# A change to a kernel

A Trainium2 kernel in Tile for eight cores. Each change is traced through the code before it is run; then its result is given, and at the end why.

## The inputs

From the reference program:

~~~python
kernel_name = 'mk_seq_postln_d1_jaxref_r8_668b85'
~~~

The reference program's inputs, by name, type and shape, before any split over the cores:

~~~text
L0_attn_x: bfloat16 [1, 2048, 128]
L0_attn_q_proj_weight: bfloat16 [128, 128]
L0_attn_k_proj_weight: bfloat16 [128, 128]
L0_attn_v_proj_weight: bfloat16 [128, 128]
L0_attn_o_proj_weight: bfloat16 [128, 128]
L0_ffn_ln1_w: bfloat16 [128]
L0_ffn_ln1_b: bfloat16 [128]
L0_ffn_w_qkv: bfloat16 [128, 384]
L0_ffn_w_proj: bfloat16 [128, 128]
L0_ffn_ln2_w: bfloat16 [128]
L0_ffn_ln2_b: bfloat16 [128]
L0_ffn_gate_w: bfloat16 [128, 8]
L0_ffn_gate_b: bfloat16 [8]
L0_ffn_w1: bfloat16 [8, 128, 512]
L0_ffn_w2: bfloat16 [8, 512, 128]
~~~

## The kernel

This version passes the check below.

~~~python
import numpy as np
import ml_dtypes
from concourse import mybir
import concourse.bass as bass
AF = mybir.ActivationFunctionType
ALU = mybir.AluOpType
F32 = mybir.dt.float32
F16 = mybir.dt.float16
BF = mybir.dt.bfloat16
U32 = mybir.dt.uint32
G8 = [list(range(8))]
SCALE = float(1.0 / np.sqrt(8.0))
EPS = 1e-5
SHIFT2 = 40.0
def input_shard_spec():
    return {}
def _tables():
    inv = 1.0 / 10000.0 ** (np.arange(0, 8, 2, dtype=np.float32) / 8)
    ang = np.arange(2048, dtype=np.float32)[:, None] * inv.astype(np.float32)
    cos, sin = np.cos(ang), np.sin(ang)
    p = np.arange(128)
    d = p % 8
    C = cos[:, d // 2].T
    S = sin[:, d // 2].T * np.where(d % 2 == 0, -1.0, 1.0)[:, None]
    CS = np.stack([C, S], 1).reshape(128, 2, 16, 16, 8)
    CS = np.ascontiguousarray(CS.transpose(2, 0, 1, 4, 3)).reshape(4, 4, 128, 2, 128)
    CS = np.ascontiguousarray(CS.transpose(0, 2, 3, 1, 4)).reshape(4, 128, 2, 512).astype(np.float16)
    hm = (p[:, None] // 8 == np.arange(16)[None, :]).astype(np.float32)
    r, pp = p[:, None] // 16, p[:, None] % 16
    ii = np.arange(16)[None, :]
    dm = np.stack([np.where(8 * pp + r <= 8 * ii + c, 3e38, 0.0) for c in range(8)], 1)
    kk = np.arange(128)[None, :]
    cau = (128 * np.arange(8)[:, None] + 8 * (kk % 16) + kk // 16)[None] - 8 * p[:, None, None]
    ipm = np.zeros((128, 256), np.float32)
    ipm[p, p] = 1.0
    ipm[p, 128 + (p ^ 1)] = 1.0
    return CS, hm, dm.astype(ml_dtypes.bfloat16), ipm.astype(ml_dtypes.bfloat16), cau.astype(np.float16)
def kernel(tc, ins, outs):
    nc = tc.nc
    CS, hm, dm, ipm, cau = _tables()
    d_cs = nc.inline_tensor(CS, name="tab_cs")
    d_hm = nc.inline_tensor(hm, name="tab_hm")
    d_dm = nc.inline_tensor(np.ascontiguousarray(dm), name="tab_dm")
    d_id = nc.inline_tensor(np.eye(128, dtype=np.float32), name="tab_id")
    d_ip = nc.inline_tensor(ipm, name="tab_ip")
    d_cau = nc.inline_tensor(np.ascontiguousarray(cau), name="tab_cau")
    d_io = nc.inline_tensor(np.tile(np.arange(8, dtype=np.float32), (128, 1)), name="tab_iota")
    LO, HI = float(2.0 ** -120), float(2.0 ** 100)
    x = ins["L0_attn_x"]
    out = outs[0]
    with (
        tc.sbuf_pool(name="const", bufs=1) as cp,
        tc.sbuf_pool(name="pp", bufs=6) as ppool,
        tc.sbuf_pool(name="wk", bufs=2) as wk,
        tc.psum_pool(name="sc", bufs=2) as scp,
        tc.psum_pool(name="acc", bufs=1) as accp,
        tc.psum_pool(name="ms", bufs=2) as msp,
    ):
        head = tc.manual_schedule(engines={mybir.EngineType.PE, mybir.EngineType.Activation, mybir.EngineType.DVE})
        head.__enter__()
        pid = nc.vector.partition_id()
        xn = cp.tile([128, 2, 1024], BF, name="xn")
        xv = x[0].rearrange("(t p r) d -> p t (r d)", t=2, p=128, r=8)
        wq = cp.tile([128, 4, 128], BF, name="wq")
        ip = cp.tile([128, 256], BF, name="ip")
        idf = cp.tile([128, 128], F32, name="idf")
        cs = cp.tile([128, 2, 2048], F16, name="cs")
        hmt = cp.tile([128, 16], F32, name="hmt")
        dma = cp.tile([128, 8, 16], BF, name="dma")
        iot = cp.tile([128, 8], F32, name="iot")
        idb = ip[:, 0:128]
        def wld(eng, n, k):
            eng.dma_start(out=wq[:, n, :], in_=ins[f"L0_attn_{k}_proj_weight"][:, :])
        nc.sync.dma_start(out=xn[:, 0, :], in_=xv[:, 0, :])
        nc.scalar.dma_start(out=ip[:], in_=d_ip[:])
        wld(nc.sync, 1, "k")
        nc.scalar.dma_start(out=hmt[:], in_=d_hm[:])
        wld(nc.sync, 0, "q")
        nc.sync.dma_start(out=cs[:, :, 0:512], in_=d_cs[:][0])
        nc.sync.dma_start(out=cs[:, :, 512:1024], in_=d_cs[:][1])
        wld(nc.sync, 2, "v")
        nc.sync.dma_start(out=xn[:, 1, :], in_=xv[:, 1, :])
        nc.sync.dma_start(out=dma[:], in_=d_dm[:])
        nc.sync.dma_start(out=cs[:, :, 1024:1536], in_=d_cs[:][2])
        nc.sync.dma_start(out=cs[:, :, 1536:2048], in_=d_cs[:][3])
        wld(nc.sync, 3, "o")
        nc.sync.dma_start(out=idf[:], in_=d_id[:])
        wqkv = cp.tile([128, 384], BF, name="wqkv")
        nc.sync.dma_start(out=wqkv[:], in_=ins["L0_ffn_w_qkv"][:, :])
        wpr = cp.tile([128, 128], BF, name="wpr")
        nc.sync.dma_start(out=wpr[:], in_=ins["L0_ffn_w_proj"][:, :])
        lnb = cp.tile([128, 4], BF, name="lnb")
        for n, k in enumerate(("ln1_w", "ln1_b", "ln2_w", "ln2_b")):
            nc.sync.dma_start(out=lnb[:, n:n + 1], in_=ins[f"L0_ffn_{k}"][:].rearrange("(p o) -> p o", o=1))
        gwb = cp.tile([128, 8], BF, name="gwb")
        nc.sync.dma_start(out=gwb[:], in_=ins["L0_ffn_gate_w"][:, :])
        gbb = cp.tile([1, 8], BF, name="gbb")
        nc.sync.dma_start(out=gbb[:], in_=ins["L0_ffn_gate_b"][:].rearrange("(o e) -> o e", o=1))
        nc.sync.dma_start(out=iot[:], in_=d_io[:])
        w1 = cp.tile([128, 8, 512], BF, name="w1")
        nc.sync.dma_start(out=w1[:], in_=ins["L0_ffn_w1"][:, :, :].rearrange("e d h -> d e h"))
        w2 = cp.tile([128, 4, 8, 128], BF, name="w2")
        for c in range(4):
            nc.sync.dma_start(out=w2[:, c, :, :], in_=ins["L0_ffn_w2"][:, 128 * c:128 * c + 128, :].rearrange("e p d -> p e d"))
        mh = cp.tile([128, 2], F32, name="mh")
        nc.vector.memset(mh[:], -0.5)
        one1 = cp.tile([1, 128], F32, name="one1")
        nc.vector.memset(one1[:], 1.0)
        v1 = cp.tile([128, 16, 16, 9], F16, name="v1")
        nc.gpsimd.memset(v1[:, :, :, 8:9], 1.0)
        dP = [cp.tile([128, 16, 128], BF, name=f"dP{k}") for k in range(8)]
        for k in range(1, 8):
            nc.gpsimd.memset(dP[k][:, :, 0:16 * k], 0.0)
        pays = []
        for t in range(2):
            pay = cp.tile([128, 272], F16, name=f"pay{t}")
            nc.gpsimd.memset(pay[:, 128:272].rearrange("p (h e) -> p h e", e=9)[:, :, 8:9], 1.0)
            pays.append(pay)
        rxs = [cp.tile([128, 8, 272], F16, name=f"rx{t}") for t in range(2)]
        ros = [cp.tile([128, 8, 128], BF, name=f"ro{t}") for t in range(2)]
        recs = cp.tile([128, 4, 16], F32, name="recs")
        xT = cp.tile([128, 2, 8, 8, 16], BF, name="xT")
        xTf = xT[:].rearrange("p t k r q -> p (t k r q)")
        k1 = cp.tile([128, 2048], F16, name="k1")
        wT = cp.tile([128, 6, 128], BF, name="wT")
        qbd1 = cp.tile([128, 2, 16, 128], F16, name="qbd1")
        qbd2 = cp.tile([128, 2, 16, 128], F16, name="qbd2")
        hmx = cp.tile([128, 16, 128], F16, name="hmx")
        dmt = cp.tile([128, 16], BF, name="dmt")
        xoT = cp.tile([128, 2, 128], BF, name="xoT")
        WQ, WQS, WK, WKS, WV, WO = range(6)
        def tr_w(specs, cpy=None, pool=msp, tag="ms"):
            ps = pool.tile([128, 2, 128], BF, name="ps_w", tag=tag)
            for n, (src, sw, dst) in enumerate(specs):
                nc.tensor.transpose(ps[:, n, :], wq[:, src, :], ip[:, 128 * sw:128 * sw + 128])
            d0 = specs[0][2]
            (cpy or nc.vector.tensor_copy)(wT[:, d0:d0 + len(specs), :], ps[:, 0:len(specs), :])
        def half_x(t, hf, cpy):
            ps = msp.tile([128, 4, 128], BF, name="ps_x", tag="ms")
            for r in range(4):
                nc.tensor.transpose(ps[:, r, :], xn[:, t, 512 * hf + 128 * r:512 * hf + 128 * r + 128], idb)
            cpy(xT[:, t, :, 4 * hf:4 * hf + 4, :].rearrange("p k r q -> p r k q"), ps[:].rearrange("p r (k q) -> p r k q", q=16))
        def kmm(kb0, nb, pool, tag):
            n = 128 * nb
            ps = pool.tile([128, 2, 256], F32, name="ps_k", tag=tag)
            for w in range(2):
                nc.tensor.matmul(ps[:, w, 0:n], wT[:, (WK, WKS)[w], :], xTf[:, 128 * kb0:128 * kb0 + n], start=True, stop=True)
            return ps
        def kmul(kb0, nb, ps):
            n = 128 * nb
            t1 = wk.tile([128, 2, 256], F16, name="rt1", tag="rt1", bufs=3)
            nc.vector.tensor_tensor(t1[:, :, 0:n], ps[:, :, 0:n], cs[:, :, 128 * kb0:128 * kb0 + n], op=ALU.mult)
            return t1
        def kadd(kb0, nb, t1, eng):
            n = 128 * nb
            eng.tensor_tensor(k1[:, 128 * kb0:128 * kb0 + n], t1[:, 0, 0:n], t1[:, 1, 0:n], op=ALU.add)
        def kpart(kb0, nb, pool, tag, add=None):
            kadd(kb0, nb, kmul(kb0, nb, kmm(kb0, nb, pool, tag)), add or nc.vector)
        def chunk_v(ch, cpy=None):
            ps = msp.tile([128, 4, 128], F32, name="ps_v", tag="ms")
            for b in range(4):
                o = 512 * ch + 128 * b
                nc.tensor.matmul(ps[:, b, :], xTf[:, o:o + 128], wT[:, WV, :], start=True, stop=True)
            (cpy or nc.vector.tensor_copy)(v1[:, 4 * ch:4 * ch + 4, :, 0:8], ps[:].rearrange("p b (h e) -> p b h e", e=8))
        def bd(dst, src, h0=0, h1=16, eng=None):
            (eng or nc.vector).tensor_tensor(dst[:, h0:h1, :], hmx[:, h0:h1, :], src.unsqueeze(1).to_broadcast([128, h1 - h0, 128]), op=ALU.mult)
        def q_x(t):
            nc.vector.tensor_copy(xoT[:, t, :].rearrange("p (k q) -> p k q", q=16), xT[:, t, :, bass.ds(pid, 1), :].rearrange("p k o q -> p k (o q)"))
        def q_mm(t):
            ps = msp.tile([128, 2, 128], F32, name="ps_q", tag="ms")
            for w in range(2):
                nc.tensor.matmul(ps[:, w, :], wT[:, (WQ, WQS)[w], :], xoT[:, t, :], start=True, stop=True)
            return ps
        def q_mul(t, ps):
            tq = cs[:, :, 1024 * t:1024 * t + 1024].rearrange("p w (k r q) -> p w k r q", k=8, r=8)
            t1 = wk.tile([128, 2, 128], F16, name="qt", tag="qt")
            nc.vector.tensor_tensor(t1[:].rearrange("p w (k q) -> p w k q", q=16), ps[:].rearrange("p w (k q) -> p w k q", q=16), tq[:, :, :, bass.ds(pid, 1), :].rearrange("p w k o q -> p w k (o q)"), op=ALU.mult)
            return t1
        def q_add(t1):
            q1 = wk.tile([128, 128], F16, name="q1", tag="q1")
            nc.vector.tensor_tensor(q1[:], t1[:, 0, :], t1[:, 1, :], op=ALU.add)
            return q1
        pend = []
        def flush(k=0):
            while len(pend) > k:
                pend.pop(0)()
        LAG = 2
        def group(kT, vfn, qbd, t, h0, nh, acc, first, last, i0=0, diag=False, bias=0.0, nm=None):
            n = 128 - i0
            hb = nh // 2
            ps = scp.tile([128, 2, 512], F32, name="ps_s", tag="sc")
            for b in range(2):
                hs = slice(h0 + b * hb, h0 + (b + 1) * hb)
                if nm is not None:
                    nc.tensor.matmul(ps[:, b, 0:hb * n], one16[:], nm[:, hs, i0:128], start=True, stop=False)
                if nm is not None and diag:
                    nc.tensor.matmul(ps[:, b, 0:hb * n], idb, dmn[:, 0:hb, 0:n], start=False, stop=False)
                nc.tensor.matmul(ps[:, b, 0:hb * n], kT, qbd[:, t, hs, i0:128], start=nm is None, stop=True)
            if diag:
                P = dP[i0 // 16][:, h0:h0 + nh, :]
            else:
                P = ppool.tile([128, 8, 128], BF, name="P", tag="P")
            nc.scalar.activation(P[:, 0:nh, i0:128].rearrange("p (b j) n -> p b j n", b=2), ps[:, :, 0:hb * n].rearrange("p b (j n) -> p b j n", j=hb), AF.Exp, scale=SCALE, bias=bias)
            if diag:
                pv = P[:, 0:nh, i0:i0 + 16]
                nc.vector.tensor_tensor(pv, pv, dmt[:].unsqueeze(1).to_broadcast([128, nh, 16]), op=ALU.min)
            def do_pv():
                for j in range(nh):
                    nc.tensor.matmul(acc[:, h0 + j, :], P[:, j, :], vfn(h0 + j), start=first and h0 + j == 0, stop=last, skip_group_check=True)
            pend.append(do_pv)
            flush(LAG)
        def rstd(src, dst):
            nc.gpsimd.tensor_tensor(dst, src, mh[:, 0:src.shape[1]], op=ALU.pow)
        def ln_stats(y):
            st = wk.tile([128, 6], F32, name="st", tag="st")
            nc.vector.bn_stats(st[:], y)
            mv = wk.tile([128, 2], F32, name="mv", tag="mv")
            nc.vector.bn_aggr(mv[:], st[:])
            return mv
        x1s = [cp.tile([128, 128], F32, name=f"x1_{t}") for t in range(2)]
        def normalise(acc, ri):
            rec = recs[:, ri, :]
            nc.vector.reciprocal(rec, acc[:, :, 8])
            att = wk.tile([128, 16, 8], F16, name="att", tag="att")
            nc.vector.tensor_tensor(att[:], acc[:, :, 0:8], rec.unsqueeze(2).to_broadcast([128, 16, 8]), op=ALU.mult)
            return att
        idh = cp.tile([128, 128], F16, name="idh")
        nc.gpsimd.tensor_copy(idh[:], idb[:])
        lnf = cp.tile([128, 4], F32, name="lnf")
        gwf = cp.tile([128, 8], F32, name="gwf")
        gbf = cp.tile([1, 8], F32, name="gbf")
        def proj(att, w, res, name):
            ps = msp.tile([128, 128], F16, name="ps_at", tag="ms")
            nc.tensor.transpose(ps[:], att[:].rearrange("p h e -> p (h e)"), idh[:])
            aT = wk.tile([128, 128], F16, name="aT", tag="aT")
            nc.vector.tensor_copy(aT[:], ps[:])
            yield
            py = msp.tile([128, 128], F32, name="ps_y", tag="ms")
            nc.tensor.matmul(py[:], aT[:], w, start=True, stop=True)
            y = wk.tile([128, 128], F32, name=name, tag=name)
            nc.vector.tensor_tensor(y[:], py[:], res, op=ALU.add)
            yield
            return y
        def fin1(t, acc):
            att = normalise(acc, t)
            yield
            y = yield from proj(att, wT[:, WO, :], xn[:, t, bass.ds(pid * 128, 128)], "y1")
            mv = ln_stats(y[:])
            tt = wk.tile([128, 2], F32, name="tt", tag="tt")
            nc.vector.tensor_scalar(tt[:, 0:1], mv[:, 1:2], EPS, None, op0=ALU.add)
            rt = wk.tile([128, 1], F32, name="rt", tag="rt")
            nc.vector.reciprocal(rt[:], tt[:, 0:1])
            nc.vector.tensor_scalar(tt[:, 1:2], mv[:, 1:2], rt[:], EPS, op0=ALU.mult, op1=ALU.add)
            rr = wk.tile([128, 2], F32, name="rr", tag="rr")
            rstd(tt[:], rr[:])
            yield
            x1 = x1s[t]
            nc.vector.tensor_scalar(x1[:], y[:], mv[:, 0:1], rr[:, 0:1], op0=ALU.subtract, op1=ALU.mult)
            z = wk.tile([128, 128], F32, name="z", tag="z")
            nc.vector.tensor_scalar(z[:], x1[:], rr[:, 1:2], None, op0=ALU.mult)
            yield
            pz = msp.tile([128, 128], F32, name="ps_z", tag="ms")
            nc.tensor.transpose(pz[:], z[:], idf[:])
            xf = wk.tile([128, 128], F32, name="xf", tag="xf")
            nc.vector.tensor_scalar(xf[:], pz[:], lnf[:, 0:1], lnf[:, 1:2], op0=ALU.mult, op1=ALU.add)
            xh = wk.tile([128, 2, 128], F16, name="xh", tag="xh")
            nc.vector.tensor_copy(xh[:, 0, :], xf[:])
            nc.vector.tensor_tensor(xh[:, 1, :], xf[:], xh[:, 0, :], op=ALU.subtract)
            yield
            yield
            pay = pays[t]
            pk = msp.tile([128, 128], F32, name="ps_k2", tag="ms")
            for q in range(2):
                nc.tensor.matmul(pk[:], wqkv[:, 128:256], xh[:, q, :], start=q == 0, stop=q == 1)
            nc.vector.tensor_copy(pay[:, 0:128], pk[:])
            yield
            pv = msp.tile([128, 128], F32, name="ps_v2", tag="ms")
            for q in range(2):
                nc.tensor.matmul(pv[:], xh[:, q, :], wqkv[:, 256:384], start=q == 0, stop=q == 1)
            nc.vector.tensor_copy(pay[:, 128:272].rearrange("p (h e) -> p h e", e=9)[:, :, 0:8], pv[:].rearrange("p (h e) -> p h e", e=8))
            yield
            with tc.collective(replica_groups=G8, shared_outs=[rxs[t][:]], sems=1) as cc:
                (r,) = cc.sems
                cc.remote_dma_broadcast_einops(rxs[t][:], pay[:], remote_sem=r, repeat="R p f -> S p R f")
                cc.wait_inc(r, 16, acquire=[rxs[t][:]])
            pq = msp.tile([128, 128], F32, name="ps_q2", tag="ms")
            for q in range(2):
                nc.tensor.matmul(pq[:], wqkv[:, 0:128], xh[:, q, :], start=q == 0, stop=q == 1)
            q2 = wk.tile([128, 128], F16, name="q2", tag="q2")
            nc.vector.tensor_copy(q2[:], pq[:])
            yield
            bd(qbd2[:, t], q2[:], 0, 8)
            yield
            bd(qbd2[:, t], q2[:], 8, 16)
            yield
        bads = cp.tile([128, 2], F16, name="bads")
        rxb = cp.tile([128, 8, 2], F16, name="rxb")
        ones1 = cp.tile([128, 1], F16, name="ones1")
        nc.vector.memset(ones1[:], 1.0)
        def flag():
            f0 = wk.tile([128, 64], F32, name="f0", tag="f0")
            rv = recs[:].rearrange("p a h -> p (a h)")
            nc.vector.tensor_scalar(f0[:], rv, LO, None, op0=ALU.is_ge)
            nc.vector.scalar_tensor_tensor(f0[:], rv, HI, f0[:], op0=ALU.is_le, op1=ALU.mult)
            fm = wk.tile([128, 1], F32, name="fm", tag="fm")
            nc.vector.tensor_reduce(fm[:], f0[:], axis=mybir.AxisListType.X, op=ALU.min)
            nc.vector.tensor_scalar(bads[:], fm[:].to_broadcast([128, 2]), -1.0, 1.0, op0=ALU.mult, op1=ALU.add)
            with tc.collective(replica_groups=G8, shared_outs=[rxb[:]], sems=1) as cc:
                (r,) = cc.sems
                cc.remote_dma_broadcast_einops(rxb[:], bads[:], remote_sem=r, repeat="R p f -> S p R f")
                cc.wait_inc(r, 16, acquire=[rxb[:]])
        def flag_value():
            pf = msp.tile([1, 16], F32, name="ps_f", tag="ms")
            nc.tensor.matmul(pf[:], ones1[:], rxb[:].rearrange("p r f -> p (r f)"), start=True, stop=True)
            fs = wk.tile([1, 1], F32, name="fs", tag="fs")
            nc.vector.tensor_reduce(fs[:], pf[:], axis=mybir.AxisListType.X, op=ALU.add)
            fi = cp.tile([1, 1], mybir.dt.int32, name="fi")
            nc.vector.tensor_copy(fi[:], fs[:])
            return fi
        def fin2(t, acc, lut, hook=None):
            x1 = x1s[t]
            att = normalise(acc, 2 + t)
            yield
            if hook:
                hook()
            x2 = yield from proj(att, wpr[:], x1[:], "x2")
            r0 = wk.tile([128, 128], F32, name="r0", tag="r0")
            nc.gpsimd.tensor_tensor(r0[:], x1[:], x2[:], op=ALU.add)
            mv = ln_stats(x2[:])
            tt = wk.tile([128, 2], F32, name="tt", tag="tt")
            nc.vector.tensor_scalar(tt[:, 0:1], mv[:, 1:2], EPS, None, op0=ALU.add)
            rr = wk.tile([128, 2], F32, name="rr", tag="rr")
            rstd(tt[:, 0:1], rr[:, 0:1])
            yield
            z = wk.tile([128, 128], F32, name="z", tag="z")
            nc.vector.tensor_scalar(z[:], x2[:], mv[:, 0:1], rr[:, 0:1], op0=ALU.subtract, op1=ALU.mult)
            pz = msp.tile([128, 128], F32, name="ps_z", tag="ms")
            nc.tensor.transpose(pz[:], z[:], idf[:])
            xf = wk.tile([128, 128], F32, name="xf", tag="xf")
            nc.vector.tensor_scalar(xf[:], pz[:], lnf[:, 2:3], lnf[:, 3:4], op0=ALU.mult, op1=ALU.add)
            xh = wk.tile([128, 128], F16, name="xg", tag="xg")
            nc.vector.tensor_copy(xh[:], xf[:])
            yield
            yield
            pl = msp.tile([128, 8], F32, name="ps_l", tag="ms")
            nc.tensor.matmul(pl[:], one1[:], gbf[:], start=True, stop=False)
            nc.tensor.matmul(pl[:], xf[:], gwf[:], start=False, stop=True)
            mx = wk.tile([128, 8], F32, name="mx", tag="mx")
            nc.vector.max(mx[:], pl[:])
            ix = wk.tile([128, 8], U32, name="ix", tag="ix")
            nc.vector.max_index(ix[:], mx[:], pl[:])
            ixf = wk.tile([128, 1], F32, name="ixf", tag="ixf")
            nc.vector.tensor_copy(ixf[:], ix[:, 0:1])
            ohh = wk.tile([128, 8], F16, name="ohh", tag="ohh")
            nc.vector.tensor_scalar(ohh[:], iot[:], ixf[:], None, op0=ALU.is_equal)
            yield
            yield
            xm = wk.tile([128, 8, 128], F16, name="xm", tag="xm")
            for hf in range(2):
                po = msp.tile([128, 4, 128], F32, name="ps_oh", tag="ms")
                for e in range(4):
                    nc.tensor.matmul(po[:, e, :], ohh[:, 4 * hf + e:4 * hf + e + 1].to_broadcast([128, 128]), idh[:], start=True, stop=True)
                nc.vector.tensor_tensor(xm[:, 4 * hf:4 * hf + 4, :], po[:], xh[:].unsqueeze(1).to_broadcast([128, 4, 128]), op=ALU.mult)
                yield
            ph = msp.tile([128, 4, 128], F32, name="ps_h", tag="ms")
            for c in range(4):
                for e in range(8):
                    nc.tensor.matmul(ph[:, c, :], w1[:, e, 128 * c:128 * c + 128], xm[:, e, :], start=e == 0, stop=e == 7)
                    if (8 * c + e) % 3 == 2:
                        yield
            hT = wk.tile([128, 4, 128], F16, name="hT", tag="hT")
            oh = wk.tile([128, 8], F32, name="oh", tag="oh")
            if lut:
                nc.scalar.activation(hT[:], ph[:], AF.Gelu_apprx_tanh)
                nc.vector.tensor_copy(oh[:], ohh[:])
            else:
                u = wk.tile([128, 4, 128], F32, name="gu", tag="gu")
                hs = wk.tile([128, 4, 128], F32, name="hs", tag="hs")
                nc.vector.tensor_copy(hs[:], ph[:])
                nc.vector.tensor_tensor(u[:], hs[:], hs[:], op=ALU.mult)
                nc.vector.scalar_tensor_tensor(u[:], u[:], float(1.0 / 0.044715), hs[:], op0=ALU.add, op1=ALU.mult)
                yield
                yield
                yield
                nc.scalar.activation(u[:], u[:], AF.Tanh, scale=float(np.sqrt(2 / np.pi) * 0.044715))
                nc.vector.scalar_tensor_tensor(hT[:], u[:], 1.0, hs[:], op0=ALU.add, op1=ALU.mult)
                nc.vector.tensor_scalar(oh[:], ohh[:], 0.5, None, op0=ALU.mult)
                yield
                yield
            cur = r0
            for hf in range(2):
                py = msp.tile([128, 4, 128], F32, name="ps_y2", tag="ms")
                for c in range(4):
                    nc.tensor.matmul(py[:], hT[:, c, :], w2[:, c, 4 * hf:4 * hf + 4, :], start=c == 0, stop=c == 3)
                    yield
                for e in range(4):
                    nxt = wk.tile([128, 128], F32, name="x3", tag="x3")
                    nc.vector.scalar_tensor_tensor(nxt[:], py[:, e, :], oh[:, 4 * hf + e:4 * hf + e + 1], cur[:], op0=ALU.mult, op1=ALU.add)
                    cur = nxt
                yield
            mv = ln_stats(cur[:])
            nc.vector.tensor_scalar(tt[:, 1:2], mv[:, 1:2], EPS, None, op0=ALU.add)
            rstd(tt[:, 1:2], rr[:, 1:2])
            ob = wk.tile([128, 128], BF, name="ob", tag="ob")
            nc.vector.tensor_scalar(ob[:], cur[:], mv[:, 0:1], rr[:, 1:2], op0=ALU.subtract, op1=ALU.mult)
            yield
            with tc.collective(replica_groups=G8, shared_outs=[ros[t][:]], sems=1) as cc:
                (r,) = cc.sems
                cc.remote_dma_broadcast_einops(ros[t][:], ob[:], remote_sem=r, repeat="R p f -> S p R f")
                cc.wait_inc(r, 16, acquire=[ros[t][:]])
            nc.sync.dma_start(out=out[0].rearrange("(t p r) d -> t p (r d)", t=2, p=128, r=8)[t], in_=ros[t][:].rearrange("p r d -> p (r d)"))
            yield
        def step(gen, n=1):
            for _ in range(n):
                if gen is not None and next(gen, 1) is None:
                    pass
        def chain(*fs):
            for f in fs:
                f()
                yield
        VC, SC = nc.vector.tensor_copy, nc.scalar.copy
        half_x(0, 0, SC)
        tr_w([(1, 0, WK), (1, 1, WKS)], VC, scp, "sc")
        half_x(0, 1, VC)
        tr_w([(0, 0, WQ), (0, 1, WQS)], VC, scp, "sc")
        nc.scalar.copy(hmx[:], hmt[:].unsqueeze(2).to_broadcast([128, 16, 128]))
        kps = kmm(0, 1, scp, "sc")
        q_x(0)
        qps = q_mm(0)
        tr_w([(2, 0, WV)], SC, scp, "sc")
        t1 = kmul(0, 1, kps)
        t2 = q_mul(0, qps)
        kadd(0, 1, t1, nc.vector)
        q1 = q_add(t2)
        chunk_v(0, SC)
        bd(qbd1[:, 0], q1[:], 0, 4)
        bd(qbd1[:, 0], q1[:], 4, 8)
        half_x(1, 0, SC)
        half_x(1, 1, SC)
        head.__exit__(None, None, None)
        nc.vector.tensor_copy(dmt[:], dma[:, bass.ds(pid, 1), :].rearrange("p o i -> p (o i)"))
        bd(qbd1[:, 0], q1[:], 8, 16)
        accA1 = accp.tile([128, 16, 9], F32, name="accA1", tag="aA")
        accB1 = accp.tile([128, 16, 9], F32, name="accB1", tag="aB")
        def l1(t, kb, acc, nm=None, last=None):
            dg = kb >= 8 * t
            i0 = 16 * (kb - 8 * t) if dg else 0
            nh = 16 if i0 >= 64 else 8
            for h0 in range(0, 16, nh):
                group(k1[:, 128 * kb:128 * kb + 128], lambda h: v1[:, kb, h, :], qbd1, t, h0, nh, acc, kb == 0, kb == (8 * t + 7 if last is None else last), i0, dg, nm=nm)
                yield
        qh = {}
        def q_t1():
            qh[0] = q_mul(1, q_mm(1))
        def q_t1b():
            qh[1] = q_add(qh[0])
        def late_consts():
            nc.gpsimd.tensor_copy(lnf[:], lnb[:])
            nc.gpsimd.tensor_copy(gwf[:], gwb[:])
            nc.gpsimd.tensor_copy(gbf[:], gbb[:])
        PL = nc.gpsimd
        bg = chain(lambda: kpart(1, 1, msp, "ms"), lambda: q_x(1), lambda: kpart(2, 2, msp, "ms"), q_t1, q_t1b,
                   lambda: (bd(qbd1[:, 1], qh[1][:], 0, 8), bd(qbd1[:, 1], qh[1][:], 8, 16, PL)),
                   lambda: kpart(4, 2, msp, "ms"), lambda: chunk_v(1), lambda: kpart(6, 2, msp, "ms"),
                   lambda: tr_w([(3, 0, WO)]), late_consts,
                   lambda: kpart(8, 2, msp, "ms", PL), lambda: chunk_v(2), lambda: kpart(10, 2, msp, "ms", PL),
                   lambda: kpart(12, 2, msp, "ms", PL), lambda: kpart(14, 2, msp, "ms", PL), lambda: chunk_v(3))
        with tc.manual_schedule(engines={mybir.EngineType.PE, mybir.EngineType.Activation}):
            ga = [l1(0, kb, accA1) for kb in range(8)]
            gb = [l1(1, kb, accB1, last=7) for kb in range(16)]
            seq = [ga[0]] * 2 + [ga[1]] * 2 + [ga[2]] * 2 + [ga[3]] * 2
            seq += [gb[0], ga[4], gb[0], gb[1], ga[5], gb[1], gb[2], ga[6], gb[2], gb[3], ga[7], gb[3]]
            seq2 = [gb[4]] * 2 + [gb[8]] * 2 + [gb[9]] * 2 + [gb[5]] * 2 + [gb[10]] * 2 + [gb[11]] * 2
            seq2 += [gb[12], gb[6], gb[13], gb[6], gb[14], gb[7], gb[15], gb[7]]
            for g in seq:
                next(g)
                step(bg)
            f1a = None
            for n, g in enumerate(seq2):
                next(g)
                step(bg)
                if n >= 2:
                    f1a = f1a or fin1(0, accA1)
                    step(f1a)
            step(f1a, 50)
            accA2 = accp.tile([128, 16, 9], F32, name="accA2", tag="aA")
            def l2(t, src, slot, acc, first, last, nm=None):
                rx = rxs[src]
                vv = rx[:, slot, 128:272].rearrange("p (h e) -> p h e", e=9)
                for h0 in (0, 8):
                    group(rx[:, slot, 0:128], lambda h: vv[:, h, :], qbd2, t, h0, 8, acc, first, last, bias=-SHIFT2 if nm is None else 0.0, nm=nm)
                    yield
            f1b = None
            for s in range(8):
                for _ in l2(0, 0, s, accA2, s == 0, False):
                    if f1b is None and s >= 1:
                        f1b = fin1(1, accB1)
                    step(f1b)
            step(f1b, 50)
            for s in range(8):
                for _ in l2(0, 1, s, accA2, False, s == 7):
                    pass
            accB2 = accp.tile([128, 16, 9], F32, name="accB2", tag="aB")
            f2a = None
            for src in range(2):
                for s in range(8):
                    for _ in l2(1, src, s, accB2, src == 0 and s == 0, src == 1 and s == 7):
                        if f2a is None and s >= 1:
                            f2a = fin2(0, accA2, False)
                        step(f2a)
            step(f2a, 50)
            flush()
        step(fin2(1, accB2, True, flag), 60)
        fi = flag_value()
        flagv = nc.values_load(fi[0:1, 0:1], min_val=0, max_val=4096)
        with tc.If(flagv > 0):
            one16 = cp.tile([16, 128], F32, name="one16")
            nc.vector.memset(one16[:], 1.0)
            dmn = cp.tile([128, 8, 128], BF, name="dmn")
            nc.gpsimd.memset(dmn[:], 0.0)
            nc.vector.tensor_scalar(dmn[:, :, 0:16], dmt[:].unsqueeze(1).to_broadcast([128, 8, 16]), 1.0, -1e30, op0=ALU.is_lt, op1=ALU.mult)
            cau_t = cp.tile([128, 8, 128], F16, name="cau_t")
            nc.sync.dma_start(out=cau_t[:], in_=d_cau[:])
            cf = cp.tile([128, 1], F32, name="cf")
            nc.vector.tensor_copy(cf[:], iot[:, bass.ds(pid, 1)])
            cmask = cp.tile([128, 8, 128], F32, name="cmask")
            nc.vector.tensor_scalar(cmask[:], cau_t[:], cf[:], -3e38, op0=ALU.is_gt, op1=ALU.mult)
            sm = cp.tile([128, 512], F32, name="sm")
            mxs = cp.tile([128, 16, 4], F32, name="mxs")
            mxm = cp.tile([128, 16], F32, name="mxm")
            nmb = cp.tile([16, 16, 128], F32, name="nmb")
            def rowmax(qbd, t, chunks):
                for h in range(16):
                    for n, (kc, mk) in enumerate(chunks):
                        ps = scp.tile([128, 512], F32, name="ps_m", tag="sc")
                        nc.tensor.matmul(ps[:], qbd[:, t, h, :], kc, start=True, stop=True)
                        src = ps
                        if mk is not None:
                            nc.vector.tensor_tensor(sm[:], ps[:], mk, op=ALU.add)
                            src = sm
                        nc.vector.tensor_reduce(mxs[:, h, n:n + 1], src[:], axis=mybir.AxisListType.X, op=ALU.max)
                nc.vector.tensor_reduce(mxm[:], mxs[:, :, 0:len(chunks)], axis=mybir.AxisListType.X, op=ALU.max)
                pm = msp.tile([16, 128], F32, name="ps_mt", tag="ms")
                nc.tensor.transpose(pm[:], mxm[:], idf[:])
                mt = wk.tile([16, 128], F32, name="mt", tag="mt")
                nc.vector.tensor_scalar(mt[:], pm[:], -1.0, None, op0=ALU.mult)
                nc.vector.tensor_tensor(nmb[:], mt[:].unsqueeze(1).to_broadcast([16, 16, 128]), idf[0:16, 0:16].unsqueeze(2).to_broadcast([16, 16, 128]), op=ALU.mult)
            for t in range(2):
                cm = cmask[:].rearrange("p k n -> p (k n)")
                rowmax(qbd1, t, [(k1[:, 512 * c:512 * c + 512], None if c < 2 * t else cm[:, 512 * (c - 2 * t):512 * (c - 2 * t) + 512]) for c in range(2 * t + 2)])
                acc = accp.tile([128, 16, 9], F32, name=f"accS{t}", tag="aA")
                for kb in range(8 * t + 8):
                    for _ in l1(t, kb, acc, nmb):
                        pass
                flush()
                step(fin1(t, acc), 60)
            for t in range(2):
                rowmax(qbd2, t, [(rxs[src][:, 4 * a:4 * a + 4, 0:128], None) for src in range(2) for a in range(2)])
                acc = accp.tile([128, 16, 9], F32, name=f"accT{t}", tag="aA")
                for src in range(2):
                    for sl in range(8):
                        for _ in l2(t, src, sl, acc, src == 0 and sl == 0, src == 1 and sl == 7, nmb):
                            pass
                flush()
                step(fin2(t, acc, True), 60)
~~~

## The check

Each version is built for the chip and then run in the instruction-level simulator with its race detector on. The run must end, and the outputs must be finite and agree with the reference within bounds. A version can fail by a data race, a semaphore race, a deadlock, NaN or inf, wrong values, a read of memory that it has not written, or a refusal by the build. The simulator fills memory that was never written with NaN and refuses most reads of bytes that still belong to an earlier tile. Tile gives a tile its slot at its first write; tiles of one tag take their slots in the order in which the code first writes them, while other ready work may be reordered; a deadlock over slots is found when the kernel is built.

## Change 1, to the kernel above

~~~diff
--- before.py
+++ after.py
@@ -296,120 +296,207 @@
         bads = cp.tile([128, 2], F16, name="bads")
         rxb = cp.tile([128, 8, 2], F16, name="rxb")
         ones1 = cp.tile([128, 1], F16, name="ones1")
-        nc.vector.memset(ones1[:], 1.0)
-        def flag():
-            f0 = wk.tile([128, 64], F32, name="f0", tag="f0")
-            rv = recs[:].rearrange("p a h -> p (a h)")
-            nc.vector.tensor_scalar(f0[:], rv, LO, None, op0=ALU.is_ge)
-            nc.vector.scalar_tensor_tensor(f0[:], rv, HI, f0[:], op0=ALU.is_le, op1=ALU.mult)
+        nc.gpsimd.memset(ones1[:], 1.0)
+        preok = cp.tile([128, 16], F32, name="preok")
+        avg = cp.tile([128, 128], F32, name="avg")
+        nc.gpsimd.memset(avg[:], 1.0 / 128.0)
+        wgc = cp.tile([128, 8], F32, name="wgc")
+        gB = cp.tile([128, 8], F32, name="gB")
+        iou = cp.tile([128, 8], U32, name="iou")
+        def in_range(dst, src, prev):
+            nc.vector.scalar_tensor_tensor(dst, src, LO, prev, op0=ALU.is_ge, op1=ALU.mult)
+            nc.vector.scalar_tensor_tensor(dst, src, HI, dst, op0=ALU.is_le, op1=ALU.mult)
+        def flag_pre():
+            nc.vector.memset(preok[:], 1.0)
+            for ri in range(3):
+                in_range(preok[:], recs[:, ri, :], preok[:])
+        def flag_local():
+            in_range(preok[:], recs[:, 3, :], preok[:])
             fm = wk.tile([128, 1], F32, name="fm", tag="fm")
-            nc.vector.tensor_reduce(fm[:], f0[:], axis=mybir.AxisListType.X, op=ALU.min)
+            nc.vector.tensor_reduce(fm[:], preok[:], axis=mybir.AxisListType.X, op=ALU.min)
             nc.vector.tensor_scalar(bads[:], fm[:].to_broadcast([128, 2]), -1.0, 1.0, op0=ALU.mult, op1=ALU.add)
+        def flag_send():
             with tc.collective(replica_groups=G8, shared_outs=[rxb[:]], sems=1) as cc:
                 (r,) = cc.sems
                 cc.remote_dma_broadcast_einops(rxb[:], bads[:], remote_sem=r, repeat="R p f -> S p R f")
                 cc.wait_inc(r, 16, acquire=[rxb[:]])
+        fi = cp.tile([1, 1], mybir.dt.int32, name="fi")
         def flag_value():
             pf = msp.tile([1, 16], F32, name="ps_f", tag="ms")
             nc.tensor.matmul(pf[:], ones1[:], rxb[:].rearrange("p r f -> p (r f)"), start=True, stop=True)
             fs = wk.tile([1, 1], F32, name="fs", tag="fs")
             nc.vector.tensor_reduce(fs[:], pf[:], axis=mybir.AxisListType.X, op=ALU.add)
-            fi = cp.tile([1, 1], mybir.dt.int32, name="fi")
             nc.vector.tensor_copy(fi[:], fs[:])
-            return fi
-        def fin2(t, acc, lut, hook=None):
+        def gate_consts():
+            nc.vector.tensor_copy(iou[:], iot[:])
+            wg = wk.tile([128, 8], F32, name="wg", tag="wg")
+            nc.vector.tensor_scalar(wg[:], gwf[:], lnf[:, 2:3], None, op0=ALU.mult)
+            yield
+            yield
+            pm = msp.tile([128, 2, 8], F32, name="ps_g", tag="ms")
+            nc.tensor.matmul(pm[:, 0, :], avg[:], wg[:], start=True, stop=True)
+            nc.tensor.matmul(pm[:, 1, :], one1[:], gbf[:], start=True, stop=False)
+            nc.tensor.matmul(pm[:, 1, :], lnf[:, 3:4].to_broadcast([128, 128]), gwf[:], start=False, stop=True)
+            nc.vector.tensor_tensor(wgc[:], wg[:], pm[:, 0, :], op=ALU.subtract)
+            nc.vector.tensor_copy(gB[:], pm[:, 1, :])
+            yield
+        def rstd1(mv, name):
+            r = wk.tile([128, 1], F32, name=name, tag=name)
+            nc.gpsimd.scalar_tensor_tensor(r[:], mv[:, 1:2], EPS, mh[:, 0:1], op0=ALU.add, op1=ALU.pow)
+            return r
+        def send_out(t, cur):
+            mv = ln_stats(cur[:])
+            rr = rstd1(mv, "rro")
+            ob = wk.tile([128, 128], BF, name="ob", tag="ob")
+            nc.vector.tensor_scalar(ob[:], cur[:], mv[:, 0:1], rr[:], op0=ALU.subtract, op1=ALU.mult)
+            with tc.collective(replica_groups=G8, shared_outs=[ros[t][:]], sems=1) as cc:
+                (r,) = cc.sems
+                cc.remote_dma_broadcast_einops(ros[t][:], ob[:], remote_sem=r, repeat="R p f -> S p R f")
+                cc.wait_inc(r, 16, acquire=[ros[t][:]])
+            nc.sync.dma_start(out=out[0].rearrange("(t p r) d -> t p (r d)", t=2, p=128, r=8)[t], in_=ros[t][:].rearrange("p r d -> p (r d)"))
+        def gate(t, acc, tail, fill, hook):
             x1 = x1s[t]
             att = normalise(acc, 2 + t)
-            yield
-            if hook:
-                hook()
-            x2 = yield from proj(att, wpr[:], x1[:], "x2")
+            if tail:
+                hook(0)
+            fill(2)
+            yield
+            ps = msp.tile([128, 128], F16, name="ps_at", tag="ms")
+            nc.tensor.transpose(ps[:], att[:].rearrange("p h e -> p (h e)"), idh[:])
+            aT = wk.tile([128, 128], F16, name="aT", tag="aT")
+            nc.vector.tensor_copy(aT[:], ps[:])
+            fill(1)
+            yield
+            py = msp.tile([128, 128], F32, name="ps_y", tag="ms")
+            nc.tensor.matmul(py[:], aT[:], wpr[:], start=True, stop=True)
+            x2 = wk.tile([128, 128], F32, name="x2", tag="x2")
+            nc.vector.tensor_tensor(x2[:], py[:], x1[:], op=ALU.add)
+            fill(1)
+            mv = ln_stats(x2[:])
+            rr = rstd1(mv, "rr2")
             r0 = wk.tile([128, 128], F32, name="r0", tag="r0")
             nc.gpsimd.tensor_tensor(r0[:], x1[:], x2[:], op=ALU.add)
-            mv = ln_stats(x2[:])
-            tt = wk.tile([128, 2], F32, name="tt", tag="tt")
-            nc.vector.tensor_scalar(tt[:, 0:1], mv[:, 1:2], EPS, None, op0=ALU.add)
-            rr = wk.tile([128, 2], F32, name="rr", tag="rr")
-            rstd(tt[:, 0:1], rr[:, 0:1])
-            yield
-            z = wk.tile([128, 128], F32, name="z", tag="z")
-            nc.vector.tensor_scalar(z[:], x2[:], mv[:, 0:1], rr[:, 0:1], op0=ALU.subtract, op1=ALU.mult)
-            pz = msp.tile([128, 128], F32, name="ps_z", tag="ms")
-            nc.tensor.transpose(pz[:], z[:], idf[:])
-            xf = wk.tile([128, 128], F32, name="xf", tag="xf")
-            nc.vector.tensor_scalar(xf[:], pz[:], lnf[:, 2:3], lnf[:, 3:4], op0=ALU.mult, op1=ALU.add)
+            if tail:
+                hook(1)
+            yield
+            px = msp.tile([128, 128], F32, name="ps_z", tag="ms")
+            nc.tensor.transpose(px[:], x2[:], idf[:])
+            xt = wk.tile([128, 128], F32, name="xt2", tag="xt2")
+            (nc.scalar.copy if tail else nc.vector.tensor_copy)(xt[:], px[:])
+            z = wk.tile([128, 128], F16, name="zh", tag="zh")
+            nc.vector.tensor_scalar(z[:], x2[:], mv[:, 0:1], rr[:], op0=ALU.subtract, op1=ALU.mult)
+            fill(1)
+            yield
+            pl = msp.tile([128, 8], F32, name="ps_l", tag="ms")
+            nc.tensor.matmul(pl[:], xt[:], wgc[:], start=True, stop=True)
+            lg = wk.tile([128, 8], F32, name="lg", tag="lg")
+            nc.vector.scalar_tensor_tensor(lg[:], pl[:], rr[:], gB[:], op0=ALU.mult, op1=ALU.add)
+            mx = wk.tile([128, 8], F32, name="mx", tag="mx")
+            nc.vector.max(mx[:], lg[:])
+            ix = wk.tile([128, 8], U32, name="ix", tag="ix")
+            nc.vector.max_index(ix[:], mx[:], lg[:])
+            ohh = wk.tile([128, 8], F16, name="ohh", tag="ohh")
+            nc.vector.tensor_tensor(ohh[:], iou[:], ix[:, 0:1].to_broadcast([128, 8]), op=ALU.is_equal)
+            fill(1)
+            pz = msp.tile([128, 128], F16, name="ps_zh", tag="ms")
+            nc.tensor.transpose(pz[:], z[:], idh[:])
             xh = wk.tile([128, 128], F16, name="xg", tag="xg")
-            nc.vector.tensor_copy(xh[:], xf[:])
-            yield
-            yield
-            pl = msp.tile([128, 8], F32, name="ps_l", tag="ms")
-            nc.tensor.matmul(pl[:], one1[:], gbf[:], start=True, stop=False)
-            nc.tensor.matmul(pl[:], xf[:], gwf[:], start=False, stop=True)
-            mx = wk.tile([128, 8], F32, name="mx", tag="mx")
-            nc.vector.max(mx[:], pl[:])
-            ix = wk.tile([128, 8], U32, name="ix", tag="ix")
-            nc.vector.max_index(ix[:], mx[:], pl[:])
-            ixf = wk.tile([128, 1], F32, name="ixf", tag="ixf")
-            nc.vector.tensor_copy(ixf[:], ix[:, 0:1])
-            ohh = wk.tile([128, 8], F16, name="ohh", tag="ohh")
-            nc.vector.tensor_scalar(ohh[:], iot[:], ixf[:], None, op0=ALU.is_equal)
-            yield
-            yield
+            if tail:
+                nc.scalar.activation(xh[:], pz[:], AF.Identity, scale=lnf[:, 2:3], bias=lnf[:, 3:4])
+            else:
+                nc.vector.tensor_scalar(xh[:], pz[:], lnf[:, 2:3], lnf[:, 3:4], op0=ALU.mult, op1=ALU.add)
+            fill(2)
+            yield
+            if not tail:
+                yield
+            return r0, ohh, xh
+        def mask_x(xm, xh, ohh, e0, n, pool, tag):
+            po = pool.tile([128, n, 128], F32, name="ps_oh", tag=tag)
+            for e in range(n):
+                nc.tensor.matmul(po[:, e, :], ohh[:, e0 + e:e0 + e + 1].to_broadcast([128, 128]), idh[:], start=True, stop=True)
+            nc.vector.tensor_tensor(xm[:, e0:e0 + n, :], po[:], xh[:].unsqueeze(1).to_broadcast([128, n, 128]), op=ALU.mult)
+        def fin2a(t, acc):
+            r0, ohh, xh = yield from gate(t, acc, False, lambda n: None, None)
             xm = wk.tile([128, 8, 128], F16, name="xm", tag="xm")
             for hf in range(2):
-                po = msp.tile([128, 4, 128], F32, name="ps_oh", tag="ms")
-                for e in range(4):
-                    nc.tensor.matmul(po[:, e, :], ohh[:, 4 * hf + e:4 * hf + e + 1].to_broadcast([128, 128]), idh[:], start=True, stop=True)
-                nc.vector.tensor_tensor(xm[:, 4 * hf:4 * hf + 4, :], po[:], xh[:].unsqueeze(1).to_broadcast([128, 4, 128]), op=ALU.mult)
+                mask_x(xm, xh, ohh, 4 * hf, 4, msp, "ms")
                 yield
+            flag_pre()
+            oh = wk.tile([128, 8], F32, name="oh", tag="oh")
+            nc.vector.tensor_scalar(oh[:], ohh[:], 0.5, None, op0=ALU.mult)
             ph = msp.tile([128, 4, 128], F32, name="ps_h", tag="ms")
             for c in range(4):
                 for e in range(8):
                     nc.tensor.matmul(ph[:, c, :], w1[:, e, 128 * c:128 * c + 128], xm[:, e, :], start=e == 0, stop=e == 7)
-                    if (8 * c + e) % 3 == 2:
+                    if e % 4 == 3:
                         yield
-            hT = wk.tile([128, 4, 128], F16, name="hT", tag="hT")
-            oh = wk.tile([128, 8], F32, name="oh", tag="oh")
-            if lut:
-                nc.scalar.activation(hT[:], ph[:], AF.Gelu_apprx_tanh)
-                nc.vector.tensor_copy(oh[:], ohh[:])
-            else:
-                u = wk.tile([128, 4, 128], F32, name="gu", tag="gu")
-                hs = wk.tile([128, 4, 128], F32, name="hs", tag="hs")
-                nc.vector.tensor_copy(hs[:], ph[:])
-                nc.vector.tensor_tensor(u[:], hs[:], hs[:], op=ALU.mult)
-                nc.vector.scalar_tensor_tensor(u[:], u[:], float(1.0 / 0.044715), hs[:], op0=ALU.add, op1=ALU.mult)
-                yield
-                yield
-                yield
-                nc.scalar.activation(u[:], u[:], AF.Tanh, scale=float(np.sqrt(2 / np.pi) * 0.044715))
-                nc.vector.scalar_tensor_tensor(hT[:], u[:], 1.0, hs[:], op0=ALU.add, op1=ALU.mult)
-                nc.vector.tensor_scalar(oh[:], ohh[:], 0.5, None, op0=ALU.mult)
-                yield
-                yield
+            hT = wk.tile([128, 4, 128], F16, name="hT", tag="hT", bufs=1)
+            u = wk.tile([128, 4, 128], F32, name="gu", tag="gu", bufs=1)
+            hs = wk.tile([128, 4, 128], F32, name="hs", tag="hs", bufs=1)
+            nc.vector.tensor_copy(hs[:], ph[:])
+            nc.vector.tensor_tensor(u[:], hs[:], hs[:], op=ALU.mult)
+            nc.vector.scalar_tensor_tensor(u[:], u[:], float(1.0 / 0.044715), hs[:], op0=ALU.add, op1=ALU.mult)
+            yield
+            yield
+            nc.scalar.activation(u[:], u[:], AF.Tanh, scale=float(np.sqrt(2 / np.pi) * 0.044715))
+            nc.vector.scalar_tensor_tensor(hT[:], u[:], 1.0, hs[:], op0=ALU.add, op1=ALU.mult)
+            yield
+            yield
             cur = r0
             for hf in range(2):
                 py = msp.tile([128, 4, 128], F32, name="ps_y2", tag="ms")
                 for c in range(4):
                     nc.tensor.matmul(py[:], hT[:, c, :], w2[:, c, 4 * hf:4 * hf + 4, :], start=c == 0, stop=c == 3)
-                    yield
+                    if c < 3:
+                        yield
                 for e in range(4):
                     nxt = wk.tile([128, 128], F32, name="x3", tag="x3")
                     nc.vector.scalar_tensor_tensor(nxt[:], py[:, e, :], oh[:, 4 * hf + e:4 * hf + e + 1], cur[:], op0=ALU.mult, op1=ALU.add)
                     cur = nxt
                 yield
-            mv = ln_stats(cur[:])
-            nc.vector.tensor_scalar(tt[:, 1:2], mv[:, 1:2], EPS, None, op0=ALU.add)
-            rstd(tt[:, 1:2], rr[:, 1:2])
-            ob = wk.tile([128, 128], BF, name="ob", tag="ob")
-            nc.vector.tensor_scalar(ob[:], cur[:], mv[:, 0:1], rr[:, 1:2], op0=ALU.subtract, op1=ALU.mult)
-            yield
-            with tc.collective(replica_groups=G8, shared_outs=[ros[t][:]], sems=1) as cc:
-                (r,) = cc.sems
-                cc.remote_dma_broadcast_einops(ros[t][:], ob[:], remote_sem=r, repeat="R p f -> S p R f")
-                cc.wait_inc(r, 16, acquire=[ros[t][:]])
-            nc.sync.dma_start(out=out[0].rearrange("(t p r) d -> t p (r d)", t=2, p=128, r=8)[t], in_=ros[t][:].rearrange("p r d -> p (r d)"))
-            yield
+            send_out(t, cur)
+            yield
+        def fin2b(t, acc, hook):
+            jn = [0]
+            def fill(n):
+                for _ in range(n):
+                    jk = accp.tile([128, 512], F32, name="junk", tag="aA")
+                    nc.tensor.matmul(jk[:], wqkv[:, 0:128], w1[:, jn[0] % 8, :], start=True, stop=True)
+                    jn[0] += 1
+            nc.scalar.activation(gel[:], mh[:, 0:1], AF.Gelu_apprx_tanh)
+            r0, ohh, xh = yield from gate(t, acc, True, fill, hook)
+            xm = wk.tile([128, 8, 128], F16, name="xm", tag="xm")
+            for p in range(4):
+                mask_x(xm, xh, ohh, 2 * p, 2, msp, "ms")
+            py = accp.tile([128, 128], F32, name="ps_yb", tag="aB")
+            hTs = {}
+            def first(p):
+                ph = scp.tile([128, 2, 4, 128], F32, name="ps_hb", tag="sc")
+                for e in range(2):
+                    for c in range(4):
+                        nc.tensor.matmul(ph[:, e, c, :], w1[:, 2 * p + e, 128 * c:128 * c + 128], xm[:, 2 * p + e, :], start=True, stop=True)
+                hTs[p] = wk.tile([128, 2, 4, 128], F16, name="hTb", tag="hTb")
+                nc.scalar.activation(hTs[p][:], ph[:], AF.Gelu_apprx_tanh)
+            def second(p):
+                for e in range(2):
+                    for c in range(4):
+                        nc.tensor.matmul(py[:], hTs[p][:, e, c, :], w2[:, c, 2 * p + e, :], start=p + e + c == 0, stop=p == 3 and e == 1 and c == 3)
+            first(0)
+            first(1)
+            second(0)
+            first(2)
+            second(1)
+            first(3)
+            second(2)
+            if hook:
+                hook(2)
+            second(3)
+            cur = wk.tile([128, 128], F32, name="x3", tag="x3")
+            nc.vector.tensor_tensor(cur[:], py[:], r0[:], op=ALU.add)
+            yield
+            send_out(t, cur)
+            yield
+        gel = cp.tile([128, 1], F32, name="gel")
         def step(gen, n=1):
             for _ in range(n):
                 if gen is not None and next(gen, 1) is None:
@@ -497,21 +584,25 @@
                         f1b = fin1(1, accB1)
                     step(f1b)
             step(f1b, 50)
+            gc = gate_consts()
             for s in range(8):
                 for _ in l2(0, 1, s, accA2, False, s == 7):
-                    pass
+                    step(gc)
             accB2 = accp.tile([128, 16, 9], F32, name="accB2", tag="aB")
             f2a = None
+            cnt = 0
             for src in range(2):
                 for s in range(8):
                     for _ in l2(1, src, s, accB2, src == 0 and s == 0, src == 1 and s == 7):
-                        if f2a is None and s >= 1:
-                            f2a = fin2(0, accA2, False)
+                        cnt += 1
+                        if cnt == 2:
+                            f2a = fin2a(0, accA2)
                         step(f2a)
+            flush()
             step(f2a, 50)
-            flush()
-        step(fin2(1, accB2, True, flag), 60)
-        fi = flag_value()
+            def hook(k):
+                (flag_local, flag_send, flag_value)[k]()
+            step(fin2b(1, accB2, hook), 60)
         flagv = nc.values_load(fi[0:1, 0:1], min_val=0, max_val=4096)
         with tc.If(flagv > 0):
             one16 = cp.tile([16, 128], F32, name="one16")
@@ -562,4 +653,4 @@
                         for _ in l2(t, src, sl, acc, src == 0 and sl == 0, src == 1 and sl == 7, nmb):
                             pass
                 flush()
-                step(fin2(t, acc, True), 60)
+                step(fin2b(t, acc, lambda k: None), 60)
~~~

### Trace

1. The hunks, in order.
- `ones1` memset moves to Pool. New const tiles: `preok`, `avg`, `wgc`, `gB`, `iou`, `gel`; `fi` moves up.
- `flag` splits into `flag_pre`, `flag_local`, `flag_send`, `flag_value`.
- `gate_consts` folds ln2 and the gate weights (tag ms).
- `rstd1` is a Pool `scalar_tensor_tensor`. `send_out` holds the last norm and the output collective.
- `gate`, `mask_x`, `fin2a`, `fin2b` replace `fin2`. New uses: `junk` in tag aA, `ps_yb` in aB, `ps_hb` in sc, `hTb` in wk. Tags hT, gu and hs drop to bufs=1.
- The main loop steps `gc`, starts `fin2a` at `cnt == 2`, flushes before `step(f2a, 50)`, and runs `fin2b` inside the manual schedule. The `If` body calls `fin2b`.

2. PSUM space. sc is 2 slots of [128,2,512] F32, 4096 bytes or 2 banks each, so 4 banks. aA and aB take one each and ms takes two, giving 8. `ps_hb` is 2·4·128·4 = 4096 bytes, equal to the sc slot. `junk` is 2048 bytes, exactly one bank. `ps_yb` is 512 and `ps_oh` in the tail is 1024. No tag grows beyond its banks.

3. Is `accA2` complete when `fin2a` reads it at `cnt == 2`, one group earlier than before? `pend` keeps LAG = 2 closures. After the `l2(0,1,...)` loop the last two groups of A are pending. The first group of `l2(1,...)` appends a third and `flush(LAG)` pops A's 15th of that pass. The second group pops its 16th. The yield follows `group`, so at `cnt == 2` all A products are traced, and `normalise` comes after them. At `cnt == 1` it would have been one short.

4. `fin2b` and `accB2`. `flush()` stands before `step(f2a, 50)`, so all PV products for B precede `fin2b`. `fin2a` has about 28 yields, with 31 steps in the loop and 50 after, so it ends. `fin2b` has under 10 yields against 60.

5. Junk slots. `jk` in aA first writes after `normalise` of the accumulator in that tag: `accA2` was read by `fin2a` long before, and in the fallback `accT{t}` is read by `normalise`, traced before `fill(2)`. Each jk has only its matmul as accessor, so the next waits only on earlier PE work. Its operands `wqkv` and `w1` are loaded by DMA at the start. `ps_yb` in aB follows `accB2`, read by `normalise` before. In the fallback aB is otherwise unused. Nothing is held across.

6. Can `first`/`second` deadlock on sc or hTb? PE order: first0, first1, second0, first2, second1, first3, second2, flag, second3. first2 reuses ph slot 0, freed by gelu0, which needs only first0. gelu2 reuses hTb slot 0, freed by second0, issued on PE before first2. gelu3 needs second1, also before first3. Every wait points backward in both manual orders.

7. Accumulation flags. `py` starts only at `p + e + c == 0`, which is p=0, e=0, c=0; it is alone in its bank. Each `ps_hb` matmul has K=128 complete in one, with start and stop, in 512-byte columns; the Trainium skill's PSUM page states that `first_mm` clears bits and not data, so neighbours survive. `pm` in `gate_consts`: slice 0 is finished before slice 1 starts, and slice 1 is opened by `one1`×`gbf` and added to by the `lnf` matmul with its bits set. Sound.

8. Gate algebra. Logit = rr·(x2−μ)·(w∘gw) + b·gw + gb. `avg` gives the mean over d of `wg`, `wgc = wg - mean`, and x2·wgc equals (x2−μ)·wg. `gB` is the remainder on every partition. `xt` is x2 transposed, so `pl` is [token, expert]. Rounding is fp32, only reordered.

9. Index compare. `iou` is a U32 copy of 0..7; `ix[:, 0:1]` broadcast is U32; integers below 2^24 are exact in the vector engine. `ohh` gets 0 or 1 in F16.

10. Does dropping `oh` in `fin2b` change values? For an expert not chosen, `xm` is zero, so ph is 0 and gelu is 0 at 0; summing over all experts keeps only the chosen one. In `fin2a` the 0.5 weight remains, taken from `ohh`, matching the tanh form without its half.

11. `xh`: z in F16 is transposed with F16 `idh` into an F16 PSUM tile, then scaled and biased per partition d. The scalar engine reads PSUM of any dtype, and the Trainium skill's ScalarE page allows scale and bias as [128,1] pointers.

12. `rstd1`: (var + EPS) pow −0.5, in SBUF on Pool, no PSUM operand. The Trainium skill does not say whether Pool takes this instruction; pow on Pool is used by `rstd`. A residual doubt only.

13. First writers. `lnf` and `gwf` come from `late_consts` in `bg`, 16 entries over more than 16 steps, before `gate_consts`. `gc` needs four steps of 16 and ends before `fin2a`. `preok`: `flag_pre` in `fin2a` covers recs 0..2, all written (0 and 1 by `fin1`, 2 by its own `normalise`); `flag_local` adds recs 3 after B's `normalise`. `gel` is assigned before `fin2b` is called. `mh` is memset.

14. Flag collective. `bads` is written at hook(0), sent at hook(1), and `rxb` is read by PE at hook(2) after the acquire. Could cores wait in a ring? Each core's send is traced in its own x2 stage, ahead of any wait on `rxb`. `values_load` reads `fi` after its only writer.

15. SBUF. hT, gu and hs fall from 10 KiB to 5; hTb adds 4; `xt2`, `zh`, `avg` and the small tiles add about 3. Growth is small.

16. hT, gu, hs with bufs=1: `fin2a` runs once, so no second tile contends. Its `ms` tiles are each consumed before the third request; during the B loop no other stream uses ms.

17. Weighing: no fault was found on the printed lines. The riskiest access is the early read of `accA2`, closed by `flush(LAG)` popping its last product in the second B group. What remains is builder acceptance of the Pool instruction. The forecast is a pass.

Verdict before the run: it passes the check (chance of passing: 82 in 100).

### Result

The version was refused by the build.

~~~text
ValueError: I-1529: Engine Pool is invalid for TensorScalarPtr instruction. Must be DVE. A scalar_tensor_tensor runs only on the Vector engine (DVE), and the compiler refuses the program. Use nc.vector.scalar_tensor_tensor
~~~

## Trying a fix

The message refuses Engine Pool for a TensorScalarPtr instruction, which a scalar_tensor_tensor becomes; only the Vector engine may run one. The one such call on Pool is in `rstd1`, `nc.gpsimd.scalar_tensor_tensor(r[:], mv[:, 1:2], EPS, mh[:, 0:1], ...)`, which the change added to fuse the add of `EPS` with the power. Step 12 raised this doubt but let it stand, because `rstd` uses pow on Pool; that is a `tensor_tensor`, a different instruction. The repair must supply (var + EPS) to the power -0.5 in legal instructions. A Vector `tensor_scalar` writes the sum into `r`, and `rstd` then raises it on Pool in place, the pair of operations that the passing kernel used. Mending `rstd1` serves both callers, `gate` and `send_out`. The other scalar_tensor_tensor calls are already on `nc.vector`.

~~~diff
--- before.py
+++ after.py
@@ -343,5 +343,6 @@
         def rstd1(mv, name):
             r = wk.tile([128, 1], F32, name=name, tag=name)
-            nc.gpsimd.scalar_tensor_tensor(r[:], mv[:, 1:2], EPS, mh[:, 0:1], op0=ALU.add, op1=ALU.pow)
+            nc.vector.tensor_scalar(r[:], mv[:, 1:2], EPS, None, op0=ALU.add)
+            rstd(r[:], r[:])
             return r
         def send_out(t, cur):
~~~

Both replacement instructions occur in the passing kernel, and `r` is [128,1], so `mh[:, 0:1]` matches it. The Pool step overwrites its own input element by element after the Vector write, a dependency that Tile orders. No tile or slot is added. The risk left lies in faults that the refusal hid, such as the U32 comparison into F16, the broadcast `lnf` weights or the junk matmuls; the recounted slots and accumulation flags show none. Chance of passing: 81 in 100.

The patched version passed the check.

The pass confirms that `rstd1` was the only refused call and that the split add and power build and agree with the reference in the simulator; the patched version was not run on a chip. The patch cures the fault for the check. It gives up only the fusion of the add with the power: `rstd1` is now two instructions on two engines. The rest of the change stands, and no other place needs mending.

## Why change 1 failed

The rule that decides the case is about the kind of instruction, not the ALU operation in it, and it comes from the build's message. Before the change EPS was added by `nc.vector.tensor_scalar`, and for the rstd Pool ran only the `tensor_tensor` power. That Pool was given no `scalar_tensor_tensor` is what protected these lines.

On a chip. The build refuses this version, so no program exists and nothing reaches a chip.

The trace in hindsight. Step 12 stood on the right line and weighed it wrongly. Its words "pow on Pool is used by `rstd`" check the ALU operation. The printed code has no other `scalar_tensor_tensor` on Pool: `flag`, the old `fin2` and `in_range` all use `nc.vector`. That contrast could have been seen before the run and called for a heavier weight; the message then states the rule.

Step 13 miscounts: `bg` has 17 entries, not 16. `late_consts` is the eleventh, and `seq` gives 20 steps, so its conclusion holds. Step 4's "about 28" yields in `fin2a` is 29, against 31 steps in the loop and 50 after, so that holds too. Step 1 lists `flag_value` among the pieces split from `flag`, but the kernel before the change already had it as a separate function; nothing rests on this.

Step 17 rightly named the Pool instruction as what remained, but forecast a pass. The trace named no second fault, and the patched version showed none in the check.

To carry over. When a change fuses two operations into one Pool instruction, check that Pool accepts that instruction kind; another Pool instruction using the same ALU operation does not show it. On this builder `scalar_tensor_tensor` must be issued on the Vector engine.
